# A change to a kernel

A Trainium2 kernel in raw Bass for eight cores. Each change is traced through the code before it is run; then its result is given, and at the end why.

## The inputs

The reference program's inputs, by name, type and shape, before any split over the cores:

~~~text
x: float32 [8, 256, 256]
ctx_2048: float32 [8, 1601, 256]
mask_BxS2_ff1: float32 [8, 1601]
L0_xattn_ln_w: float32 [256]
L0_xattn_ln_b: float32 [256]
L0_xattn_wq: float32 [2048, 256]
L0_xattn_wq_scale: float32 []
L0_xattn_q_in_scale: float32 [256]
L0_xattn_wqx: float32 [2048, 256]
L0_xattn_wqx_scale: float32 []
L0_xattn_qx_in_scale: float32 [256]
L0_xattn_wk: float32 [1024, 256]
L0_xattn_wk_scale: float32 []
L0_xattn_k_in_scale: float32 [256]
L0_xattn_wv: float32 [1024, 256]
L0_xattn_wv_scale: float32 []
L0_xattn_v_in_scale: float32 [256]
L0_xattn_w_kv_x: float32 [2048, 256]
L0_xattn_qln_w: float32 [128]
L0_xattn_qln_b: float32 [128]
L0_xattn_kln_w: float32 [128]
L0_xattn_kln_b: float32 [128]
L0_xattn_qxln_w: float32 [128]
L0_xattn_qxln_b: float32 [128]
L0_xattn_kxln_w: float32 [128]
L0_xattn_kxln_b: float32 [128]
L0_xattn_wproj: float32 [256, 4096]
L0_xattn_proj_w_scale: float32 []
L0_xattn_proj_in_scale: float32 []
L0_xattn_proj_smooth: float32 [4096]
L0_ffn_factors: float32 [8, 256, 256]
L0_ffn_bias: float32 [256]
L1_xattn_Wq: float32 [256, 256]
L1_xattn_bq: float32 [256]
L1_xattn_Wk: float32 [256, 256]
L1_xattn_bk: float32 [256]
L1_xattn_Wv: float32 [256, 256]
L1_xattn_bv: float32 [256]
L1_xattn_Wqf: float32 [64, 16]
L1_xattn_Wkf: float32 [64, 16]
L1_xattn_Wo: float32 [256, 256]
L1_xattn_bo: float32 [256]
L1_ffn_W_syn: float32 [1024, 256]
L1_ffn_b_syn: float32 [1024]
L1_ffn_W_out: float32 [256, 1024]
L1_ffn_b_out: float32 [256]
L1_ffn_gamma: float32 [256]
L1_ffn_beta: float32 [256]
~~~

## The kernel

This version passes the check below. Parts that the changes do not touch are left out, as marked.

~~~python
from contextlib import ExitStack
import concourse.bass as bass
from concourse import mybir
F32 = mybir.dt.float32
BF16 = mybir.dt.bfloat16
F16 = mybir.dt.float16
U16 = mybir.dt.uint16
U32 = mybir.dt.uint32
ALU = mybir.AluOpType
ACT = mybir.ActivationFunctionType
AX = mybir.AxisListType
CORES, P = 8, 128
S, H, T = 256, 256, 1601
NG, HPG, D = 8, 2, 128
ST, KC = S // P, H // P
TT = -(-T // P)
TAIL = T - (TT - 1) * P
CTX_HALVES = [(0, 1024), (1024, T)]
NCH = 2 * NG * HPG
UNITS = 1 + HPG * ST
STEPS = NG * UNITS
TP = TT * P
WCOLS = (2 * HPG + 4) * D
WMAIN, WPROJ = KC * WCOLS, 2 * HPG * H
SEG = [(0, 2 * D), (2 * D, 4 * D), (4 * D, 5 * D), (5 * D, 6 * D), (6 * D, 8 * D)]
IN_BLOCK = [0, 2, 4, 5]
PACKAGES = NG + 2
TOP = 2.0 ** 14
VALUES = 3
TINY = 1e-30
LH, LD, LF = 16, 16, 64
VW = LD + 1
N = 1024
TOPK = int(N * (1.0 - 0.9))
TOPK_ROUNDS = -(-TOPK // 8)
VALUE_BITS = 31
SCALAR_BITS = 23
WARM, BUSY, LAST_ROUNDS = 6, [3, 3, 1, 1, 3], range(5, VALUE_BITS - SCALAR_BITS)
EPS = 1e-5
SCALE = float(D) ** -0.5
ROUND = 1.5 * 2.0 ** 23
FP8_MAX = 448.0
ITEMS = [[[15], [16], [], [0]], [[1], [2], [3], []], [[4], [5], [6], [7]], [[8], [9], [10], [12]], [[], [11], [13], [14]]]
FIRST_ITEMS = {2: [0], 3: [1], 4: [2], 5: [3], 6: [4], 7: [5], 8: [10, 6], 9: [12, 7], 10: [8, 9], 11: [11], 12: [13]}
EXPS_LATE = [0, 2]
OWN = 15
FOR_SELF = 2
LAST_OF_BATCH = {2: 0, 6: 1, 9: 2}
BATCH_A = 8
HALF, TILE = ["half 0", "half 1"], ["tile 0", "tile 1"]
COLS = ["in_blocks", "ln_w", "ln_b", "qln_w", "qxln_w", "kln_w", "kxln_w", "qln_b", "qxln_b", "kln_b", "kxln_b",
        "bq", "bk", "smooth", "s_q", "s_qx", "s_k", "s_v", "s_in", "s_p"]
WIDTH = dict(in_blocks=KC * 6, ln_w=KC, ln_b=KC, bq=KC, bk=KC, smooth=NCH)
def flat(ap):
    return ap.rearrange("p a b -> p (a b)")
def tile_rows(t):
    return P if t < TT - 1 else TAIL
class Seen:
    def __init__(self):
        self.n = {}
    def next(self, sem, by=1):
        self.n[id(sem)] = self.n.get(id(sem), 0) + by
        return self.n[id(sem)]
    def uses(self, sem):
        return self.next(sem) - 1
def build(nc, x, ctx_t, mask, wg, wp, cols, rows, ident_in, gamma, beta, factors, w_small, wf, wsyn, wout, bv_rows, out):
    es = ExitStack()
    with es:
        def sb(name, shape, dt=F32):
            return es.enter_context(nc.sbuf_tensor(name, shape, dt))
        def ps(name, shape):
            return es.enter_context(nc.psum_tensor(name, shape, F32))
        def sem(name):
            return es.enter_context(nc.semaphore(name))
# ... lines 75 to 77 left out
        for c in COLS:
            col[c] = colv[:, at:at + WIDTH.get(c, 1)]
            if c == "qln_w":
                LN_AT = at
            if c == "s_q":
                S_AT = at
# ... lines 84 to 96 left out
        bd_sb = sb("bd_sb", [P, 2, 8 * LF])
# ... lines 98 to 100 left out
        kvbd = sb("kvbd", [P, LH // 2, 2 * VW])
# ... lines 102 to 146 left out
        full_ctx = nat[:, 0:KC * T]
        lkT = xp
        early = pT_cross[:].rearrange("p b t s -> p (b t s)")
        early_x = kx16[:].rearrange("p j a n -> p (j a n)")
# ... lines 151 to 153 left out
        EARLY_LV = 2 * KC * H
        small16 = early[:, 0:EARLY_LV].bitcast(F16).rearrange("p (a m k h) -> p a m k h", a=2, m=2, k=KC)
        lv_end = EARLY_LV + TT * LH * VW
        lv = early[:, EARLY_LV:lv_end].rearrange("p (t h c) -> p t h c", t=TT, h=LH)
        lkfb = [early[:, lv_end + j * N:lv_end + (j + 1) * N] for j in range(2)]
        syn_sb = w16m[0][:].rearrange("p a n -> p (a n)").bitcast(F32).rearrange("p (k n) -> p k n", k=KC)
        wout_sb = w16m[1][:].rearrange("p a n -> p (a n)").bitcast(F32).rearrange("p (c h) -> p c h", h=H)
# ... lines 161 to 169 left out
        lqT = stage[:, :, 0:S]
        big = early
        lqf = big[:, 0:8 * S].rearrange("p (a s) -> p a s", a=8)
        hidT = big[:, 8 * S:16 * S].rearrange("p (a s) -> p a s", a=8)
        z = big[:, 16 * S:16 * S + ST * N].rearrange("p (s n) -> p s n", s=ST)
        zw = xp[:, :, 0:N]
        den = sb("den", [P, ST * LH])
        m8 = sb("m8", [P, 8])
        bound = sb("bound", [P, 1])
        bound_bits = bound[:].bitcast(U16)
        found, found_next = sb("found", [P, 1]), sb("found_next", [P, 1])
        count, step = sb("count", [P, 2]), sb("step", [P, 2])
        compared = [early[:, 24 * S:24 * S + N // 2].bitcast(BF16), pT_self[:].rearrange("p h t s -> p (h t s)")[:, 0:N // 2].bitcast(BF16)]
        yout = xn
        pS = ps("pS", [P, 4, 512])
        pT = [ps(f"pT{i}", [P, 512]) for i in range(2)]
        pO = ps("pO", [P, 512])
        pM = ps("pM", [P, 512])
        pS_all = pS[:, :, :].rearrange("p a b -> p (a b)")
        early_in, small_in, late_in = sem("early_in"), sem("small_in"), sem("late_in")
        ctx_in = [sem(f"ctx_in{k}") for k in range(KC)]
        bd_in, mask_in, syn_in, fac_in, raw_in, out_sent = sem("bd_in"), sem("mask_in"), sem("syn_in"), sem("fac_in"), sem("raw_in"), sem("out_sent")
        NEARLY, NLATE = 3, 7
        pool_ok = sem("pool_ok")
        s_full, sc_full, s_free = sem("s_full"), sem("sc_full"), sem("s_free")
        t_full, t_free = [sem(f"t{i}_full") for i in range(2)], [sem(f"t{i}_free") for i in range(2)]
        kv_full, lv_full, o_full, r_full, o_free = sem("kv_full"), sem("lv_full"), sem("o_full"), sem("r_full"), sem("o_free")
        m_full, p_full, m_free, x_free = sem("m_full"), sem("p_full"), sem("m_free"), sem("x_free")
        xvar_ready, xrstd_ready, xn_ready = sem("xvar_ready"), sem("xrstd_ready"), sem("xn_ready")
        xT_ready, xs_ready, fm_ready, xq_ready = sem("xT_ready"), sem("xs_ready"), sem("fm_ready"), sem("xq_ready")
        ctx_scaled, ctx_hi, ctx_ready = sem("ctx_scaled"), sem("ctx_hi"), sem("ctx_ready")
        small_ready, lscale_ready, ln16_ready = sem("small_ready"), sem("lscale_ready"), sem("ln16_ready")
        lk_ready, lkf_ready, lkf_used, lv_ready = sem("lk_ready"), sem("lkf_ready"), sem("lkf_used"), sem("lv_ready")
        w_scaled, w_hi, w_made, w_used = sem("w_scaled"), sem("w_hi"), sem("w_made"), sem("w_used")
        nat_in, var_ready, norm_ready = sem("nat_in"), sem("var_ready"), sem("norm_ready")
        staged, lo_made = sem("staged"), sem("lo_made")
        max_ready, exp_done, p_ready = sem("max_ready"), sem("exp_done"), sem("p_ready")
        fq_in, fq_ready, cat_ready = sem("fq_in"), sem("fq_ready"), sem("cat_ready")
        diag_ready = sem("diag_ready")
        abs_ready, abs_scaled, fac_ready = sem("abs_ready"), sem("abs_scaled"), sem("fac_ready")
        tern_made, syn_ready, wout_ready = sem("tern_made"), sem("syn_ready"), sem("wout_ready")
        lq_ready, lqf_ready, kvbd_ready, att_ready = sem("lq_ready"), sem("lqf_ready"), sem("kvbd_ready"), sem("att_ready")
        z_full, hid_ready, hidT_ready, out_ready = sem("z_full"), sem("hid_ready"), sem("hidT_ready"), sem("out_ready")
        keys_ready, counted, bound_ready, round_done = sem("keys_ready"), sem("counted"), sem("bound_ready"), sem("round_done")
        y_full = sem("y_full")
        def operand(j, n):
            if n < 13:
                lo, w = [(0, 512), (512, 512), (1024, 256)][n - 10]
                return [qk16[:, j, a, lo:lo + w] for a in range(2)], w
            lo, w = 512 * (n - 13), 512 if n < 16 else P
            return [kx16[:, j, a, lo:lo + w] for a in range(2)], w
        def chunks(u):
            return [(0, 4), (4, 8)] if u == 0 else [(lo, min(lo + 4, TT)) for lo in range(0, TT, 4)]
        def turned(u, c):
            if u == 0:
                return pT[c % 2][:], flat(pT_self[:, c])
            lo, hi = chunks(u)[c]
            m, s = tile_rows(hi - 1), (u - 1) % 2
            return (pT[c % 2][0:m, 0:(hi - lo) * P].rearrange("p (t s) -> p t s", s=P),
                    pT_cross[0:m, (u - 1) // 2, lo:hi, s * P:s * P + P])
        def turned_by_vector(c):
            return c == 1
        def outputs_at(U):
            g, r = divmod(U, UNITS)
            if r == 3 and g < NG:
                return [(g, 0, None, 0), (g, 1, None, 1)]
            if r == 4 and g < NG:
                return [(g, 2, HALF[0] if g < NG - 1 else None, 1)]
            if g == NG:
                return [(g - 1, 3, TILE[0], 1), (g - 1, 3, TILE[1], 1)] if r == 0 else []
            if r < 3 and g > 0:
                return [[(g - 1, 2, HALF[1], 1)], [(g - 1, 3, HALF[0], 1)], [(g - 1, 3, HALF[1], 1)]][r]
            return []
        def items_at(U, slot):
            G, r = divmod(U, UNITS)
            left = [(n, 0) for n in range(14, OWN)] if U == 0 and slot == 0 else []
            return left + [(n, g) for n in ITEMS[r][slot] for g in [G if n >= OWN else G + 1] if g < NG]
        def first_items(t):
            return FIRST_ITEMS.get(t, [])
        def item_bank(slot, n):
            return (pS[:, 3, :], x_free) if slot == 2 or n in (14, 15) else (pM[:], m_free)
        def finished_at(U, late):
            return [(g, h) for g, h, part, after in outputs_at(U) if part not in (HALF[0], TILE[0]) and after == late]
        def weight_parts(j, p):
            parts = []
            if p < NG:
                raw_, w_ = [a.rearrange("p (k n) -> p k n", k=KC) for a in (wraw[:, 0:WMAIN], w16m[j][:, 0, :])]
                wl_ = w16m[j][:, 1, :].rearrange("p (k n) -> p k n", k=KC)
                for k in range(KC):
                    for c in range(4):
                        lo, hi = SEG[c]
                        b = 6 * k + IN_BLOCK[c]
                        parts.append((raw_[:, k, lo:hi], comb[:, j, b:b + 1], w_[:, k, lo:hi], wl_[:, k, lo:hi]))
                lo, hi = SEG[4]
                parts.append((raw_[:, :, lo:hi], rec[:, j, 1:2], w_[:, :, lo:hi], wl_[:, :, lo:hi]))
            if p >= 2:
                parts.append((wraw[:, WMAIN:], rec[:, j, 2:3], w16p[j][:, 0, :], w16p[j][:, 1, :]))
            return parts
# ... lines 268 to 270 left out
            def load_package(p):
                if p:
                    sp_.wait_ge(w_made, p)
                if p < NG:
                    sp_.dma_start(wraw[:, 0:WMAIN], wg[p]).then_inc(raw_in, 16)
                if p >= 2:
                    sp_.dma_start(wraw[:, WMAIN:], wp[p - 2]).then_inc(raw_in, 16)
# ... lines 278 to 306 left out
            def x_rsqrt(s0=0, s1=ST):
                pool.wait_ge(xvar_ready, seen.next(xvar_ready))
                pool.tensor_tensor(vare[:, s0:s1], mv[:, s0:s1, 1], eps_col[:, s0:s1], ALU.add)
                pool.drain()
                pool.tensor_tensor(rstd[:, s0:s1], vare[:, s0:s1], half_col[:, s0:s1], ALU.pow).then_inc(xrstd_ready, 1)
            def normalise(batch):
                rows_, stats, n = [(nat[:, 0:ST * 5 * D].rearrange("p (r d) -> p r d", d=D), mv_q, ST * 5),
                                   (kn[:, 0:BATCH_A], mv_k[:, 0:BATCH_A], BATCH_A),
                                   (kn[:, BATCH_A:TT], mv_k[:, BATCH_A:TT], TT - BATCH_A)][batch]
                pool.wait_ge(var_ready, seen.next(var_ready))
                pool.tensor_tensor(vare_n[:, 0:n], stats[:, 0:n, 1], eps_col[:, 0:n], ALU.add)
                pool.drain()
                pool.tensor_tensor(rstd_n[:, 0:n], vare_n[:, 0:n], half_col[:, 0:n], ALU.pow)
                pool.tensor_tensor(rows_, rows_, stats[:, :, 0].unsqueeze(2).to_broadcast([P, n, D]), ALU.subtract)
                pool.drain()
                pool.tensor_tensor(rows_, rows_, rstd_n[:, 0:n].unsqueeze(2).to_broadcast([P, n, D]), ALU.mult).then_inc(norm_ready, 1)
            def low_part(j, n):
                pool.wait_ge(staged, seen.next(staged))
                k = seen.n[id(staged)] - 1
                o, w = operand(j, n)
                pool.tensor_tensor(o[1], stage[:, k % 2, 0:w], o[0], ALU.subtract).then_inc(lo_made, 1)
            def round_outputs():
                k = seen.next(fq_ready) - 1
                g, h = divmod(k, 4)
                pool.wait_ge(fq_ready, k + 1)
                pool.tensor_tensor(fsum[:], fbf[:, k % 2, :], fm[:, k % 2, :], ALU.add)
                pool.drain()
                pool.tensor_tensor(catT[:, g % 2, h, :], fsum[:], fm[:, k % 2, :], ALU.subtract).then_inc(cat_ready, 1)
                pool.drain()
            def ternary_less(w, which):
                pool.wait_ge(tern_made, which + 1)
                for half in range(2):
                    pool.tensor_tensor(tern[which][half], tern[which][half], w[:, half * N:half * N + N], ALU.subtract)
                pool.drain()
            def straight_through(w, which, done):
                for half in range(2):
                    part = w[:, half * N:half * N + N]
                    pool.tensor_tensor(part, part, tern[which][half], ALU.add)
                pool.drain().then_inc(done, 1)
# ... lines 346 to 440 left out
        def _(act):
            seen = Seen()
            def copy(o, i, scale=1.0):
                return act.activation(o, i, ACT.Copy, scale=scale)
# ... lines 445 to 475 left out
            def exps(U):
                u, b = U % UNITS, U % 2
                act.wait_ge(max_ready, U + 1)
                if u == 0:
                    for v in range(4):
                        i = act.activation(xp[:, b, v * S:v * S + S], pS_all[:, v * S:v * S + S], ACT.Exp, bias=nmx[:, b, v:v + 1],
                                           scale=expscale[:, 0:1], accum_out=rsum[:, b, v:v + 1])
                else:
                    i = act.activation(xp[:, b, 0:T], pS_all[:, 0:T], ACT.Exp, bias=nmx[:, b, 0:1],
                                       scale=expscale[:, 1:2], accum_out=rsum[:, b, 0:1])
                i.then_inc(s_free, 1)
                act.drain().then_inc(exp_done, 1)
            def take_turned(U, which):
                u = U % UNITS
                for c in range(len(chunks(u))):
                    if c // 2 == which:
                        full = seen.next(t_full[c % 2])
                        if not turned_by_vector(c):
                            src, dst = turned(u, c)
                            act.wait_ge(t_full[c % 2], full)
                            copy(dst, src).then_inc(t_free[c % 2], 1)
            def outputs(U, late):
                for g, h in finished_at(U, late):
                    k = seen.next(o_full) - 1
                    act.wait_ge(o_full, k + 1)
                    if k >= 2:
                        act.wait_ge(fq_ready, k - 1)
                    if h < 2:
                        copy(fq[:, k % 2, :], pO[:, 0:S], cat_scale[:, g, h:h + 1]).then_inc(o_free, 1)
                    else:
                        copy(fraw[:, k % 2, :], pO[:, 0:S], cat_scale[:, g, h:h + 1])
                    act.drain().then_inc(fq_in, 1)
            def ternary(w, which, stages):
                scale, inverse = [absum[:, c:c + 1] for c in (which, 2 + which)]
                work = [(ACT.Identity, dict(scale=inverse, bias=round_cols[:, 0:1])), (ACT.Identity, dict(bias=round_cols[:, 1:2])),
                        (ACT.Sign, {}), (ACT.Copy, dict(scale=scale))]
                for n in stages:
                    func, kw = work[n]
                    for half in range(2):
                        dst = tern[which][half]
                        act.activation(dst, dst if n else w[:, half * N:half * N + N], func, **kw)
                    act.drain()
                if stages[-1] == len(work) - 1:
                    act.sem_inc(tern_made, 1)
            def x_transposed():
                for s in range(ST):
                    act.wait_ge(t_full[s], seen.next(t_full[s]))
                    copy(xT[:, :, s * P:s * P + P], pT[s][:, 0:KC * P].rearrange("p (k s) -> p k s", k=KC)).then_inc(t_free[s], 1)
                    act.drain().then_inc(xT_ready, 1)
            act.wait_ge(pool_ok, 1)
            for h in range(8):
                act.dma_start(bd_sb[LD * h:LD * h + LD, :, LF * h:LF * h + LF], wf).then_inc(bd_in, 16)
            act.wait_ge(early_in, 16 * NEARLY)
            act.wait_ge(t_full[0], seen.next(t_full[0]))
            for k in range(KC):
                i = act.activation(xT[:, k, :], pT[0][:, k * S:k * S + S], ACT.Identity, bias=col["ln_b"][:, k:k + 1], scale=col["ln_w"][:, k:k + 1])
            i.then_inc(t_free[0], 1)
            act.drain()
            act.wait_ge(ctx_scaled, 1)
            for lo, hi in CTX_HALVES:
                for k in range(KC):
                    i = copy(ctx16[:, 0, k, lo:hi], full_ctx[:, k * T + lo:k * T + hi], cinv[:, 1:2])
                i.then_inc(ctx_hi, 1)
            act.wait_ge(lscale_ready, 1)
            for c in range(4):
                for k in range(KC):
                    b = 6 * k + IN_BLOCK[c]
                    i = copy(xs[:, c, k * S:k * S + S], xT[:, k, :], inv_in[:, b:b + 1])
                i.then_inc(xs_ready, 1)
            for c in range(4):
                act.wait_ge(s_full, seen.next(s_full))
                w = min(512, T - 512 * c)
                for o in range(KC):
                    i = act.activation(lkT[:, o, 512 * c:512 * c + w], pS[:, 2 * (c % 2) + o, 0:w], ACT.Identity,
                                       bias=col["bk"][:, o:o + 1], scale=lscale[:, 0:1])
                i.then_inc(s_free, 1)
                act.drain().then_inc(lk_ready, 1)
                if c == 1:
                    act.wait_ge(w_scaled, 1)
                    for src, scale, hi, lo in weight_parts(0, 0)[:4]:
                        copy(hi, src, scale)
            for t in range(TT + 2):
                if t < TT:
                    m = tile_rows(t)
                    if t >= 2:
                        act.wait_ge(lkf_used, t - 1)
                    for o in range(KC):
                        act.wait_ge(t_full[o], seen.next(t_full[o]))
                        act.activation(lkfb[t % 2][0:m, 512 * o:512 * o + 512], pT[o][0:m, :], ACT.Relu).then_inc(t_free[o], 1)
                    act.drain().then_inc(lkf_ready, 1)
                if t == 0:
                    for src, scale, hi, lo in weight_parts(0, 0)[4:]:
                        i = copy(hi, src, scale)
                    i.then_inc(w_hi, 1)
                if t == 8:
                    act.wait_ge(ln16_ready, 1)
                for n in first_items(t):
                    item(n, 0)
            for U in range(STEPS + 1):
                G, r = divmod(U, UNITS)
                turns = 0 < U <= STEPS
                for n, g in items_at(U, 0):
                    item(n, g, 0)
                outputs(U, 0)
                if turns:
                    take_turned(U - 1, 0)
                if U < STEPS and r not in EXPS_LATE:
                    exps(U)
                for n, g in items_at(U, 1):
                    item(n, g, 1)
                if U < STEPS and r in EXPS_LATE:
                    exps(U)
                if U == STEPS:
                    take_turned(U - 1, 1)
                    act.wait_ge(abs_scaled, 1)
                    ternary(flat(syn_sb), 0, range(2))
# ... lines 592 to 609 left out
            for o in range(KC):
                act.wait_ge(s_full, seen.next(s_full))
                act.activation(lqT[:, o, :], pS[:, 2 + o, 0:S], ACT.Identity, bias=col["bq"][:, o:o + 1]).then_inc(s_free, 1)
                act.drain().then_inc(lq_ready, 1)
            for o in range(KC):
                act.wait_ge(s_full, seen.next(s_full))
                act.activation(flat(lqf[:, 4 * o:4 * o + 4, :]), flat(pS[:, 2 * o:2 * o + 2, :]), ACT.Relu).then_inc(s_free, 1)
                act.drain().then_inc(lqf_ready, 1)
            ternary(flat(wout_sb), 1, [2])
# ... lines 619 to 626 left out
            for f in range(4):
                act.wait_ge(t_full[f % 2], seen.next(t_full[f % 2]))
                s = 1 - f // 2
                act.activation(hidT[:, 4 * (f % 2):4 * (f % 2) + 4, s * P:s * P + P],
                               pT[f % 2][:].rearrange("p (c s) -> p c s", c=4), ACT.Relu).then_inc(t_free[f % 2], 1)
                act.drain().then_inc(hidT_ready, 1)
        @block.tensor
        def _(pe):
            seen = Seen()
            turned_at = {}
            def reuse(free):
                before = seen.uses(free)
                if before:
                    pe.wait_ge(free, before)
            def product(o, pairs, first=True, last=True, lax=False):
                for n, (a, b) in enumerate(pairs):
                    i = pe.matmul(o, a, b, start=first and n == 0, stop=last and n == len(pairs) - 1, skip_group_check=lax)
                return i
            def three(a, b):
                return [(a[0], b[0]), (a[1], b[0]), (a[0], b[1])]
            def turn_x(src):
                reuse(t_free[0])
                for k in range(KC):
                    for s in range(ST):
                        i = pe.transpose(pT[0][:, k * S + s * P:k * S + s * P + P], src[:, s, k * P:k * P + P], ident[:])
                i.then_inc(t_full[0], 1)
            def item(n, G, slot=0, in_use=False):
                w = w16m[G % 2][:].rearrange("p a (k n) -> p a k n", k=KC)
                def tokens(s, c, lo, hi, o):
                    return product(o, [(xq[:, c, k, s * P:s * P + P], w[:, a, k, lo:hi]) for k in range(KC) for a in range(2)])
# ... lines 657 to 661 left out
                if in_use:
                    pe.wait_ge(s_free, seen.n[id(s_free)])
                reuse(free)
                if n < 2:
# ... lines 666 to 690 left out
            def scores(U):
# ... lines 692 to 702 left out
                else:
                    v = u - 1
                    for c in range(4):
                        w = min(512, T - 512 * c)
                        if c == 3:
                            pe.wait_ge(x_free, seen.n[id(x_free)])
                        i = product(pS[:, c, 0:w], three([qk16[:, j, a, 2 * S + v * P:2 * S + v * P + P] for a in range(2)],
                                                         [kx16[:, j, a, 512 * c:512 * c + w] for a in range(2)]))
                i.then_inc(sc_full, 1)
            def turn(U, which):
# ... lines 713 to 717 left out
                for c, (lo, hi) in enumerate(chunks(u)):
                    if c // 2 != which:
                        continue
                    reuse(t_free[c % 2])
                    for t in range(lo, hi):
                        at = (2 * c + t % 2) * S + (t % 4) // 2 * P if u == 0 else t * P
                        m = P if u == 0 else tile_rows(t)
                        i = pe.transpose(pT[c % 2][0:m, (t - lo) * P:(t - lo) * P + P], xp[:, b, at:at + m], ident[:])
                    i.then_inc(t_full[c % 2], 1)
                    turned_at[U, c % 2] = seen.n[id(t_free[c % 2])]
            def outputs(U, late):
                for g, h, part, after in outputs_at(U):
# ... lines 730 to 733 left out
                    if part != HALF[1]:
                        for U_ in units:
                            for b in range(2):
                                pe.wait_ge(t_free[b], turned_at[U_, b])
                    if part not in (HALF[1], TILE[1]):
                        reuse(o_free)
                    if h < 2:
                        i = product(pO[:, 0:S], [(v32[:, g % VALUES, TT + t, :], pT_self[:, h, t, :]) for t in range(ST)])
                    else:
# ... lines 743 to 746 left out
                        if part not in (HALF[0], TILE[0]):
                            pe.wait_ge(diag_ready, 2 * HPG * g + 2 * (h - 2) + ST)
                            for s in range(ST):
                                i = pe.matmul(pO[:, S + s * P:S + s * P + P], ones[:], diag[:, 2 * (h - 2) + s, :], start=True, stop=True,
                                              skip_group_check=True)
                    if part not in (HALF[0], TILE[0]):
                        i.then_inc(o_full, 1)
            def project(g):
                pe.wait_ge(cat_ready, 4 * (g + 1))
                pe.wait_ge(w_made, g + 3)
                reuse(m_free)
                wp_ = w16p[g % 2][:].rearrange("p a (c h) -> p a c h", h=H)
                for s in range(ST):
                    i = product(pM[:, s * H:s * H + H], [(catT[:, g % 2, c, s * P:s * P + P], wp_[:, a, c, :])
                                                         for c in range(2 * HPG) for a in range(2)])
                i.then_inc(p_full, 1)
            def stay_busy(n, bank=None, free=s_free):
                if id(free) in seen.n:
                    pe.wait_ge(free, seen.n[id(free)])
                for _ in range(n):
                    pe.matmul(pS[:, 3, :] if bank is None else bank, ident[:], bd_sb[:, 1, :], start=True, stop=True)
            def turn_tiles(ready):
                for s in range(ST):
                    pe.wait_ge(ready, seen.next(ready))
                    reuse(t_free[s])
                    for k in range(KC):
                        i = pe.transpose(pT[s][:, k * P:k * P + P], xn[:, s, k * P:k * P + P], ident[:])
                    i.then_inc(t_full[s], 1)
            def by_tokens(weights):
                for s in range(ST):
                    pe.wait_ge(xT_ready, seen.next(xT_ready))
                    bank, free = [(pO, o_free), (pM, m_free)][s]
                    reuse(free)
                    product(bank[:, 0:H], [(xT[:, k, s * P:s * P + P], weights[:, k, :]) for k in range(KC)]).then_inc(r_full, 1)
            pe.wait_ge(early_in, 16 * NEARLY)
            pe.wait_ge(pool_ok, 1)
            pe.wait_ge(xn_ready, seen.next(xn_ready))
            turn_x(xn)
            pe.wait_ge(bd_in, 16 * 8)
            stay_busy(WARM)
            pe.wait_ge(small_ready, 1)
            for c in range(4):
                if seen.next(s_free) > 2:
                    pe.wait_ge(s_free, c - 1)
                n = min(512, T - 512 * c)
                pe.wait_ge(ctx_ready, 1 if 512 * c + n <= CTX_HALVES[0][1] else 2)
                for o in range(KC):
                    i = product(pS[:, 2 * (c % 2) + o, 0:n], [ab for k in range(KC) for ab in three(
                        [small16[:, a, 0, k, o * P:o * P + P] for a in range(2)], [ctx16[:, a, k, 512 * c:512 * c + n] for a in range(2)])])
                i.then_inc(s_full, 1)
            def features(t):
                m = tile_rows(t)
                pe.wait_ge(lk_ready, t // 4 + 1)
                for o in range(KC):
                    reuse(t_free[o])
                    pe.matmul(pT[o][0:m, :], lkT[:, o, t * P:t * P + m], bd_sb[:, 1, :], start=True, stop=True).then_inc(t_full[o], 1)
                reuse(o_free)
                i = product(pO[0:m, 0:H], [ab for k in range(KC) for ab in three(
                    [ctx16[:, a, k, t * P:t * P + m] for a in range(2)], [small16[:, a, 1, k, :] for a in range(2)])])
                i.then_inc(lv_full, 1)
            def key_values(t):
                m = tile_rows(t)
                pe.wait_ge(lkf_ready, t + 1)
                pe.wait_ge(lv_ready, t + 1)
                if t == 0:
                    pe.wait_ge(s_free, 4)
                    reuse(x_free)
                for p in range(LH // 2):
                    i = pe.matmul(pS[:, 3, p * 2 * VW:(p + 1) * 2 * VW], lkfb[t % 2][0:m, p * P:p * P + P], lv[0:m, t, 2 * p:2 * p + 2, :],
                                  start=(t == 0 and p == 0), stop=(t == TT - 1 and p == 7), skip_group_check=True)
                if t == TT - 1:
                    i.then_inc(kv_full, 1)
                pe.drain().then_inc(lkf_used, 1)
            for t in range(TT + 2):
                if t < TT:
                    features(t)
                for n in first_items(t)[:-1]:
                    item(n, 0)
                if 0 < t <= TT:
                    key_values(t - 1)
                if t in (2, 4):
                    pe.wait_ge(xq_ready, t)
                for n in first_items(t)[-1:]:
                    item(n, 0)
            for U in range(STEPS + 1):
                G, r = divmod(U, UNITS)
                turns = 0 < U <= STEPS
                if U < STEPS:
                    scores(U)
                for n, g in items_at(U, 0):
                    item(n, g, 0)
                outputs(U, 0)
                if turns:
                    turn(U - 1, 0)
                for n, g in items_at(U, 1):
                    item(n, g, 1)
# ... lines 843 to 845 left out
                if U in (0, 2):
                    stay_busy(2, pT[1][:], t_free[1])
                for n, g in items_at(U, 2):
                    item(n, g, 2, in_use=r != 0 and U < STEPS)
# ... lines 850 to 855 left out
                if U == 0:
                    stay_busy(2, pT[1][:], t_free[1])
                if G == NG - 1 and r == 3:
                    pe.wait_ge(abs_ready, 1)
                    reuse(m_free)
                    pe.matmul(pM[:, 0:2], ones[:], absum[:, 4:6], start=True, stop=True).then_inc(p_full, 1)
            project(NG - 2)
            stay_busy(1)
# ... lines 864 to 870 left out
            turn_tiles(xn_ready)
            reuse(s_free)
            seen.next(s_free)
            for s in range(ST):
                pe.wait_ge(xT_ready, seen.next(xT_ready))
                for o in range(KC):
                    i = product(pS[:, 2 + o, s * P:s * P + P], [(small_sb[:, 0, k, o * P:o * P + P], xT[:, k, s * P:s * P + P]) for k in range(KC)])
                    if s == ST - 1:
                        i.then_inc(s_full, 1)
            for p in range(LH // 2):
                if p % 4 == 0:
                    pe.wait_ge(lq_ready, p // 4 + 1)
                    seen.next(s_free)
                i = pe.matmul(pS[:, p // 2, (p % 2) * S:(p % 2) * S + S], bd_sb[:, 0, (p % 4) * P:(p % 4) * P + P], lqT[:, p // 4, :],
                              start=True, stop=True)
                if p % 4 == 3:
                    i.then_inc(s_full, 1)
            stay_busy(BUSY[2], pM[:], m_free)
            pe.wait_ge(kvbd_ready, 1)
            pe.wait_ge(lqf_ready, 2)
            reuse(s_free)
            for s in range(ST):
                for p in range(LH // 2):
# ... lines 894 to 908 left out
            for n, s in enumerate((1, 0)):
# ... lines 910 to 912 left out
                for f in range(2):
                    pe.wait_ge(hid_ready, 2 * n + f + 1)
                    reuse(t_free[f])
                    for c in range(4):
                        i = pe.transpose(pT[f][:, c * P:c * P + P], zw[:, s, (4 * f + c) * P:(4 * f + c + 1) * P], ident[:])
                    i.then_inc(t_full[f], 1)
                pe.wait_ge(wout_ready, 1)
                bank, free = [(pO, o_free), (pM, m_free)][n]
# ... lines 921 to 928 left out
        def _(dve):
            seen = Seen()
            def ts(o, i, s1, op0, s2=None, op1=None):
                if op1 is None:
                    return dve.tensor_scalar(o, i, s1, None, op0)
                return dve.tensor_scalar(o, i, s1, s2, op0, op1)
            def statistics_x(src):
                for s in range(ST):
                    dve.bn_stats(bnst[:, s, :], src[:, s, :])
                dve.drain()
                for s in range(ST):
                    dve.bn_aggr(mv[:, s, :], bnst[:, s, :])
                dve.drain().then_inc(xvar_ready, 1)
            def layernorm(src, dst):
                statistics_x(src)
                apply_x(src, dst)
            def apply_x(src, dst):
                dve.wait_ge(xrstd_ready, seen.next(xrstd_ready))
                for s in range(ST):
                    ts(dst[:, s, :], src[:, s, :], mv[:, s, 0:1], ALU.subtract, rstd[:, s:s + 1], ALU.mult)
                dve.drain()
            def across():
                dve.drain()
                dve.transpose(wturn[:], wmax[:].rearrange("p k c -> p (k c)"))
                dve.drain()
                for q in range(4):
                    dve.tensor_reduce(wquad[:, q:q + 1], wturn[32 * q:32 * q + 32, :], AX.X, ALU.max)
                dve.drain()
                dve.tensor_reduce(wall[:], wquad[:], AX.X, ALU.max)
                dve.drain()
                dve.tensor_copy(wrow[:], wall[:].to_broadcast([32, 32]))
                dve.drain()
                for q in range(4):
                    dve.transpose(wscale[32 * q:32 * q + 32, :, :].rearrange("p k c -> p (k c)"), wrow[:])
                dve.drain()
            def scales(k, n, top, inverse, reciprocal):
                ts(wtop[:, 0:n] if n < 4 else lnmax[:, 0:n], wscale[:, k % 4, 0:n], TINY, ALU.max)
                dve.drain()
                ts(inverse, wtop[:, 0:n] if n < 4 else lnmax[:, 0:n], 1.0 / top, ALU.mult)
                dve.drain()
                dve.reciprocal(reciprocal, inverse)
                dve.drain()
# ... lines 971 to 984 left out
            def raw_loads(p):
                return sum((q < NG) + (q >= 2) for q in range(p + 1))
# ... lines 987 to 1016 left out
            def statistics(batch):
                rows_, st, m_ = [([qn[:, s, h, :] for s in range(ST) for h in range(5)], bnst_q, mv_q),
                                 ([kn[:, t, :] for t in range(BATCH_A)], bnst_k[:, 0:BATCH_A], mv_k[:, 0:BATCH_A]),
                                 ([kn[:, t, :] for t in range(BATCH_A, TT)], bnst_k[:, BATCH_A:TT], mv_k[:, BATCH_A:TT])][batch]
                dve.wait_ge(nat_in, seen.next(nat_in))
                for r, row_ in enumerate(rows_):
                    dve.bn_stats(st[:, r, :], row_)
                dve.drain()
                for r in range(len(rows_)):
                    i = dve.bn_aggr(m_[:, r, :], st[:, r, :])
                i.then_inc(var_ready, 1)
            def maxima(U):
                u, b = U % UNITS, U % 2
                n, c = (4, 2) if u == 0 else (1, 3)
                dve.wait_ge(sc_full, U + 1)
                if u == 0:
                    dve.tensor_reduce(mx[:, b, 0:4], pS_all[:, 0:4 * S].rearrange("p (u t) -> p u t", t=S), AX.X, ALU.max)
                else:
                    dve.tensor_reduce(mx[:, b, 0:1], pS_all[:, 0:T], AX.X, ALU.max)
                dve.drain()
                ts(nmx[:, b, 0:n], mx[:, b, 0:n], expscale[:, c:c + 1], ALU.mult).then_inc(max_ready, 1)
# ... lines 1038 to 1052 left out
            def take_turned(U, which):
                u = U % UNITS
                for c in range(len(chunks(u))):
                    if c // 2 == which:
                        full = seen.next(t_full[c % 2])
                        if turned_by_vector(c):
                            src, dst = turned(u, c)
                            dve.wait_ge(t_full[c % 2], full)
                            dve.tensor_copy(dst, src).then_inc(t_free[c % 2], 1)
            def exponents(dst, src):
                ts(dst.bitcast(U16), src.bitcast(U16), 0x7F80, ALU.bitwise_and)
                dve.drain()
                return ts(dst, dst, 2.0 ** -6, ALU.max, 1.5 * 2.0 ** 20, ALU.mult)
            def quantise(U, late):
                for g, h in finished_at(U, late):
                    k = seen.next(fq_in) - 1
                    dve.wait_ge(fq_in, k + 1)
                    if h >= 2:
                        dve.tensor_tensor(fq[:, k % 2, :], pO[:, S:2 * S], fraw[:, k % 2, :], ALU.mult).then_inc(o_free, 1)
                        dve.drain()
                    if k >= 2:
                        dve.wait_ge(cat_ready, k - 1)
                    ts(fbf[:, k % 2, :], fq[:, k % 2, :], FP8_MAX, ALU.min, -FP8_MAX, ALU.max)
                    dve.drain()
                    exponents(fm[:, k % 2, :], fbf[:, k % 2, :]).then_inc(fq_ready, 1)
            def accumulate(g):
                dve.wait_ge(p_full, seen.next(p_full))
                for s in range(ST):
                    i = dve.scalar_tensor_tensor(out=xres[:, 0, s, :], in0=pM[:, s * H:s * H + H], scalar=proj_scale[:, g:g + 1],
                                                 in1=xres[:, 0, s, :], op0=ALU.mult, op1=ALU.add)
                i.then_inc(m_free, 1)
# ... lines 1084 to 1087 left out
            def context_maxima(k):
                dve.wait_ge(ctx_in[k], 16)
                dve.tensor_reduce(wmax[:, 0, 6 + k:7 + k], full_ctx[:, k * T:k * T + T], AX.X, ALU.max, apply_absolute_value=True)
# ... lines 1091 to 1121 left out
            dve.memset(nat[64:P, (ST * 5 + TT - 1) * D:(ST * 5 + TT) * D], 0.0)
            dve.memset(lv[:, :, :, LD:VW], 1.0)
            def fp8_tokens(c):
                dve.wait_ge(xs_ready, c + 1)
                ts(xs[:, c, :], xs[:, c, :], FP8_MAX, ALU.min, -FP8_MAX, ALU.max)
                dve.drain()
                exponents(fm0[:, c, :], xs[:, c, :])
                dve.drain().then_inc(fm_ready, 1)
# ... lines 1130 to 1156 left out
            def linear_values(t):
                m = tile_rows(t)
                dve.wait_ge(lv_full, t + 1)
                dve.scalar_tensor_tensor(out=lv[0:m, t, :, 0:LD], in0=pO[0:m, 0:H].rearrange("p (h c) -> p h c", h=LH),
                                         scalar=lscale[0:m, 1:2], in1=bvv[0:m, :].rearrange("p (h c) -> p h c", h=LH),
                                         op0=ALU.mult, op1=ALU.add).then_inc(o_free, 1)
                dve.drain()
                ts(lv[0:m, t, :, :], lv[0:m, t, :, :], mask_sb[0:m, t:t + 1], ALU.mult).then_inc(lv_ready, 1)
            for c in range(4):
                fp8_tokens(c)
            dve.wait_ge(mask_in, 32)
            linear_values(0)
            linear_values(1)
            split_weights(0, hi_by_scalar=True)
            linear_values(2)
            key_scales()
            for t in range(3, TT):
                linear_values(t)
                if t == 4:
                    block_maxima(1, 4)
                    across()
                if t == 5:
                    package_scales(1, 4)
                    statistics(0)
                if t in (6, 7, 8):
                    split_weights(1, t - 6)
                if t == 9:
                    statistics(1)
                if t == 11:
                    block_maxima(2, 5)
                    across()
                if t == 12:
                    statistics(2)
            seen.next(t_full[1], TT)
            dve.wait_ge(kv_full, 1)
            kvp = pS[:, 3, 0:LH // 2 * 2 * VW].rearrange("p (a c) -> p a c", a=LH // 2)
            dve.tensor_copy(kvbd[0:LF, :, 0:VW], kvp[0:LF, :, 0:VW])
            dve.tensor_copy(kvbd[LF:P, :, VW:2 * VW], kvp[LF:P, :, VW:2 * VW]).then_inc(x_free, 1)
            dve.drain().then_inc(kvbd_ready, 1)
            for U in range(STEPS + 1):
                G, r = divmod(U, UNITS)
                more = G + 1 < NG
                turns = 0 < U <= STEPS
                if U < STEPS:
                    maxima(U)
                if turns:
                    take_turned(U - 1, 0)
                quantise(U, 0)
                if r == 0 and G < NG:
                    package_scales(G + 2, G + 5)
                if r == 4 and G + 3 < PACKAGES:
                    block_maxima(G + 3, G + 6)
                    across()
                if r == 0 and G < NG:
                    split_weights(G + 2, 0)
                if U == 2:
                    statistics(0)
                if U < STEPS:
                    probabilities(U)
                if turns:
                    take_turned(U - 1, 1)
                if 1 <= r < 3 and G < NG:
                    split_weights(G + 2, r)
                if 1 <= r <= 3 and more and U != 1:
                    statistics(r - 1)
# ... lines 1222 to 1232 left out
            def normed(src, s):
                dve.bn_stats(bnst[:, s, :], src[:, s, :])
                dve.drain()
                dve.bn_aggr(mv[:, s, :], bnst[:, s, :])
                dve.drain().then_inc(xvar_ready, 1)
            def apply_norm(src):
                for s in range(ST):
                    dve.wait_ge(xrstd_ready, seen.next(xrstd_ready))
                    ts(xn[:, s, :], src[:, s, :], mv[:, s, 0:1], ALU.subtract, rstd[:, s:s + 1], ALU.mult)
                    dve.drain().then_inc(xn_ready, 1)
            def add_rows(dst, src, rows_):
                for s in range(ST):
                    dve.tensor_tensor(dst[:, s, :], src[:, s, :], rows_[:], ALU.add)
                dve.drain()
            def residual(dst, src):
                for s in range(ST):
                    bank, free = [(pO, o_free), (pM, m_free)][s]
                    dve.wait_ge(r_full, seen.next(r_full))
                    dve.tensor_tensor(xres[:, dst, s, :], bank[:, 0:H], xres[:, src, s, :], ALU.add).then_inc(free, 1)
                    dve.drain()
                    normed(xres[:, dst], s)
                apply_norm(xres[:, dst])
# ... lines 1255 to 1266 left out
            for s in range(ST):
                dve.wait_ge(sc_full, STEPS + 1 + s)
                num = pS[:, s, 0:LH * VW].rearrange("p (h c) -> p h c", h=LH)
                ts(den_[:, s, :], num[:, :, LD], 1e-8, ALU.add)
                dve.drain()
# ... lines 1272 to 1275 left out
                if s == ST - 1:
                    i.then_inc(s_free, 1)
                dve.drain().then_inc(att_ready, 1)
            residual(2, 1)
            add_rows(xres[:, 1, :, :], xn, b_out_rows)
            def biased(s):
                dve.wait_ge(z_full, s + 1)
                i = dve.tensor_tensor(z[:, s, :], flat(pS[:, 2 * s:2 * s + 2, :]), b_syn_rows[:], ALU.add)
                if s == ST - 1:
                    i.then_inc(s_free, 1)
                dve.drain()
            def hidden(s, least):
                for f in range(2):
                    lo, hi = f * N // 2, (f + 1) * N // 2
                    dve.scalar_tensor_tensor(out=zw[:, s, lo:hi], in0=z[:, s, lo:hi], scalar=least, in1=z[:, s, lo:hi],
                                             op0=ALU.is_ge, op1=ALU.mult).then_inc(hid_ready, 1)
# ... lines 1292 to 1328 left out
def kernel(**inputs):
# ... lines 1330 to 1336 left out
    def feature_major(w):
        return w.T.reshape(-1, P, w.shape[0]).transpose(1, 0, 2)
    def group_cols(w, g, heads):
        return feature_major(w[g * heads * D:(g + 1) * heads * D])
    def column(a):
        a = a.reshape(-1)
        return np.broadcast_to(a, (P,))[:, None] if a.size == 1 else a.reshape(-1, P).T
# ... lines 1344 to 1369 left out
    args = {k: nc.dram_tensor(k, a.shape, mybir.dt.from_np(a.dtype), kind="ExternalInput").ap() for k, a in per_core[0].items()}
    build(nc, out=nc.dram_tensor("out", (S, H), F32, kind="ExternalOutput").ap(), **args)
# ... lines 1372 to 1374 left out
~~~

## The check

Each version is built for the chip and then run in the instruction-level simulator with its race detector on. The run must end, and the outputs must be finite and agree with the reference within bounds. A version can fail by a data race, a semaphore race, a deadlock, NaN or inf, wrong values, a read of memory that it has not written, or a refusal by the build. The simulator fills memory that was never written with NaN and refuses most reads of bytes that still belong to an earlier tile. The race detector takes semaphore waits and drains, with what follows from them, as order. Queue order serves between TensorE's matmuls and transposes, except in the row-tile case below; on another engine it does not order a compute instruction's write after an earlier compute instruction's read, whatever the distance. It also counts as data races, when nothing orders them, two engines on one PSUM bank and 32-partition quadrant, reads included; two matmuls from different row tiles of one tiling mode into one bank and quadrant; and two Pool instructions in which different Q7 cores both read or both write the same 16 partitions, the cores being counted from each operand's start partition. A wait on an engine's compute instruction covers its earlier compute instructions. Most reads of SBUF or PSUM bytes last written under another tensor's name are refused, padding included.

## Change 1, to the kernel above

~~~diff
--- before.py
+++ after.py
@@ -194,6 +194,7 @@
         s_full, sc_full, s_free = sem("s_full"), sem("sc_full"), sem("s_free")
         t_full, t_free = [sem(f"t{i}_full") for i in range(2)], [sem(f"t{i}_free") for i in range(2)]
         kv_full, lv_full, o_full, r_full, o_free = sem("kv_full"), sem("lv_full"), sem("o_full"), sem("r_full"), sem("o_free")
+        f_full, f_free = sem("f_full"), sem("f_free")
         m_full, p_full, m_free, x_free = sem("m_full"), sem("p_full"), sem("m_free"), sem("x_free")
         xvar_ready, xrstd_ready, xn_ready = sem("xvar_ready"), sem("xrstd_ready"), sem("xn_ready")
         xT_ready, xs_ready, fm_ready, xq_ready = sem("xT_ready"), sem("xs_ready"), sem("fm_ready"), sem("xq_ready")
@@ -559,9 +560,9 @@
                     m = tile_rows(t)
                     if t >= 2:
                         act.wait_ge(lkf_used, t - 1)
-                    for o in range(KC):
-                        act.wait_ge(t_full[o], seen.next(t_full[o]))
-                        act.activation(lkfb[t % 2][0:m, 512 * o:512 * o + 512], pT[o][0:m, :], ACT.Relu).then_inc(t_free[o], 1)
+                    act.wait_ge(f_full, t + 1)
+                    act.activation(lkfb[t % 2][0:m, :].rearrange("p (o r n) -> p r o n", o=KC, r=4),
+                                   pS[0:m, :, 0:S].rearrange("p r (o n) -> p r o n", o=KC), ACT.Relu).then_inc(f_free, 1)
                     act.drain().then_inc(lkf_ready, 1)
                 if t == 0:
                     for src, scale, hi, lo in weight_parts(0, 0)[4:]:
@@ -796,10 +797,15 @@
                 i.then_inc(s_full, 1)
             def features(t):
                 m = tile_rows(t)
-                pe.wait_ge(lk_ready, t // 4 + 1)
+                if t == 0:
+                    pe.wait_ge(lk_ready, 4)
+                else:
+                    pe.wait_ge(f_free, t)
                 for o in range(KC):
-                    reuse(t_free[o])
-                    pe.matmul(pT[o][0:m, :], lkT[:, o, t * P:t * P + m], bd_sb[:, 1, :], start=True, stop=True).then_inc(t_full[o], 1)
+                    for r in range(4):
+                        i = pe.matmul(pS[0:m, r, o * P:o * P + P], lkT[32 * r:32 * r + 32, o, t * P:t * P + m],
+                                      bd_sb[32 * r:32 * r + 32, 1, r * P:r * P + P], start=True, stop=True, skip_group_check=True)
+                i.then_inc(f_full, 1)
                 reuse(o_free)
                 i = product(pO[0:m, 0:H], [ab for k in range(KC) for ab in three(
                     [ctx16[:, a, k, t * P:t * P + m] for a in range(2)], [small16[:, a, 1, k, :] for a in range(2)])])
@@ -809,10 +815,9 @@
                 pe.wait_ge(lkf_ready, t + 1)
                 pe.wait_ge(lv_ready, t + 1)
                 if t == 0:
-                    pe.wait_ge(s_free, 4)
-                    reuse(x_free)
+                    reuse(t_free[0])
                 for p in range(LH // 2):
-                    i = pe.matmul(pS[:, 3, p * 2 * VW:(p + 1) * 2 * VW], lkfb[t % 2][0:m, p * P:p * P + P], lv[0:m, t, 2 * p:2 * p + 2, :],
+                    i = pe.matmul(pT[0][:, p * 2 * VW:(p + 1) * 2 * VW], lkfb[t % 2][0:m, p * P:p * P + P], lv[0:m, t, 2 * p:2 * p + 2, :],
                                   start=(t == 0 and p == 0), stop=(t == TT - 1 and p == 7), skip_group_check=True)
                 if t == TT - 1:
                     i.then_inc(kv_full, 1)
@@ -1187,11 +1192,10 @@
                     across()
                 if t == 12:
                     statistics(2)
-            seen.next(t_full[1], TT)
             dve.wait_ge(kv_full, 1)
-            kvp = pS[:, 3, 0:LH // 2 * 2 * VW].rearrange("p (a c) -> p a c", a=LH // 2)
+            kvp = pT[0][:, 0:LH // 2 * 2 * VW].rearrange("p (a c) -> p a c", a=LH // 2)
             dve.tensor_copy(kvbd[0:LF, :, 0:VW], kvp[0:LF, :, 0:VW])
-            dve.tensor_copy(kvbd[LF:P, :, VW:2 * VW], kvp[LF:P, :, VW:2 * VW]).then_inc(x_free, 1)
+            dve.tensor_copy(kvbd[LF:P, :, VW:2 * VW], kvp[LF:P, :, VW:2 * VW]).then_inc(t_free[0], 1)
             dve.drain().then_inc(kvbd_ready, 1)
             for U in range(STEPS + 1):
                 G, r = divmod(U, UNITS)
~~~

### Trace

1. The hunks in order.
 - New semaphores `f_full`, `f_free`.
 - ACT key-feature step: two Relus from `pT[o]` become one Relu from `pS[0:m, :, 0:S]` into `lkfb[t % 2]`, with `f_full`/`f_free` in place of `t_full[o]`/`t_free[o]`.
 - PE `features`: two K=128 matmuls into `pT[0]`, `pT[1]` become eight K=32 matmuls into pS banks 0 to 3; the start waits become `lk_ready` 4 or `f_free` t.
 - PE `key_values`: the accumulator moves from pS bank 3 to `pT[0]`; waits on `s_free` 4 and `x_free` become `reuse(t_free[0])`.
 - DVE: `seen.next(t_full[1], TT)` goes; `kvp` reads `pT[0]`, and the second copy increments `t_free[0]` instead of `x_free`.

2. Is the block product the same? `bd_sb` gets `wf` at rows 16h and columns 64h, h = 0..7. Rows 32r..32r+31 hold heads 2r and 2r+1, whose columns are 128r..128r+127, exactly `r * P:r * P + P`. For r=3 that is rows 96..127, columns 384..511. The omitted products had zero factors outside the blocks, so nothing is lost provided the fill is zero; the fill lines are left out, but the later linear-query product takes the same tensor as block diagonal.

3. Does the layout reach `lkfb` correctly? The output of (o, r) lies in bank r, columns 128o..128o+127. The read view is `p r o n`. The write view of `(o r n)` puts it at 512o + 128r + n, where the former `512 * o` write put column 128r+n. Both views are m by 4 by 2 by 128: a partition and three free dims, 1024 elements, fp32. One ACT instruction across four banks has company in `exps`, which reads `pS_all[:, 0:T]`.

4. Row tiles: do two different ones meet in one bank? Row tile r writes only bank r, for o=0 and again for o=1. The order r=0,1,2,3,0,1,2,3 never puts tile r into another bank. The second start in a bank clears bits over the 2 KiB bank but keeps data, as the Trainium skill's PSUM page states, and neither product accumulates. Operand starts are 0/32/64/96 on both sides, the positions the TensorE page lists for row tiling. The skill does not say anything against fp32 there; a small doubt remains with the builder. Output rows are 128, or 65 at t=12, from partition 0.

5. Does `f_full` on the last matmul alone cover tiles 0 to 2? MATMULs complete in program order by the TensorE page, which calls one increment on the last tile sound, and the check counts a wait on an engine's compute instruction as covering its earlier compute instructions. ACT's wait on t+1 therefore covers all eight.

6. First trip on pS. The projection loop uses banks 2*(c%2)+o; ACT's reads for c=3 touch banks 2 and 3, followed by `act.drain().then_inc(lk_ready, 1)`, making 4. PE waits for 4 before its first row-tile write. That orders ACT's reads and, through `s_full`, PE's own full-array writes, including the WARM writes in bank 3. For t=1 PE waits `f_free` 1, for t=6 it waits 6, for t=12 it waits 12: each time ACT has read the preceding tile.

7. Can waiting for `lk_ready` 4 make a cycle? ACT waits `w_scaled` 1 after c=1. The increment is in unprinted DVE lines. In the passing version `features(1)` needed `t_free[o]` from ACT's Relu at t=0, which follows that wait, so DVE's `linear_values(1)` already had to come after `w_scaled`. Between the `fp8_tokens` loop and `linear_values(1)` stand only `mask_in` and `linear_values(0)`, and none of these printed lines increments it. The `fp8_tokens` body has `xs_ready` and `fm_ready` alone. So it comes earlier on DVE's queue, and does not need `features(0)`. PE's own projections need `s_free` c-1, not features: c=3 needs 2, given before the `w_scaled` wait. No cycle.

8. Steady loop. `features(t+1)` needs Relu t; Relu t needs `lkf_used` t-1, given by `key_values(t-2)` in PE iteration t-1. ACT items of iteration t-1 have PE partners in iteration t-1, before `features(t+1)`. The old single-buffered pT had this same dependency, and the loop advances through t=12 and on to `key_values(12)` at iteration 13.

9. The accumulator in `pT[0]`. `turn_x` makes PE's count of `t_free[0]` 1; `reuse` in `key_values(0)` makes it 2 and waits for 1, which ACT increments after reading `pT[0]` into `xT`. Columns reach 8*34 = 272 of 512. Only t=0, p=0 starts, so later pairs overwrite on clear bits and then add. Features no longer touch this bank. First items have n at most 13, so `item_bank` gives pM; the rest of `item` is partly left out.

10. After the loop, DVE waits `kv_full`, copies both halves from `pT[0]`, and the second copy brings `t_free[0]` to 2. The first `turn` reuses with count 3 and waits for 2. `turned_at` then records 3, which ACT's copy supplies. ACT's count of `t_full[0]` is 1 after `turn_x`, and `turn` raises it to 2: they agree. Increment order is forced: ACT, then DVE behind `kv_full`, then ACT behind `t_full`, so no wait can be met by the wrong one.

11. `t_full[1]` and `t_free[1]` now begin the main loop at 0. The removed 13 matched 13 removed increments, so DVE's first wait for c=1 is 1. PE's `stay_busy(2, pT[1][:], t_free[1])` at U=0 finds no entry and skips its wait; nothing has read `pT[1]` before that, and the later transposes follow on the same queue in full-array mode. Each `turned` source is written by its own transposes, 65 rows at t=12, so no byte lacks a write.

12. `x_free` lost one use and one increment together. Is `seen.n[id(x_free)]` defined at U=1? Items 14 and 15 at U=0, slot 0, both take bank 3 with `reuse(x_free)`, giving 2. Item 14 now has no `x_free` wait; bank 3's last reader was ACT's Relu of t=12. PE waited `lkf_ready` 13 in `key_values(12)`, set after ACT's drain, which closes it. The same wait protects scores(0) on banks 0 and 1, though part of `scores` is left out. DVE no longer reads pS there.

13. Dropping `s_free` 4 in `key_values` leaves PE's count at 4 and the four increments intact, so later waits keep their numbers. `lkT` is last read at t=12 under `f_full` 13, which ACT passes before any `exps` overwrites `xp`. `lkfb` still has `lkf_used`. Two more semaphores stay below the 256 on the core, of which some are reserved.

14. Nothing found leads to a failure. The riskiest new access is the row-tiled write into the four pS banks; it is closed by bank index r equal to row tile r, `pe.wait_ge(lk_ready, 4)` and `pe.wait_ge(f_free, t)`, and on leaving by `lkf_ready` 13. The leftover risk is a builder rule on fp32 row tiles or a count in unprinted lines. The forecast is a pass.

Verdict before the run: it passes the check (chance of passing: 87 in 100).

### Result

The version passed the check. It also gave the right result on a Trainium2 chip.

## Why change 1 passed

A near version failed with a data race:

~~~text
PsumBankConflict: PSUM bank conflict (core 0): Activation READ(pS) and the earlier PE WRITE(pS) both use PSUM bank 0, partitions 0-31, and nothing orders them: the earlier instruction is PE instruction #77 and engine Activation is only synchronized with PE instructions through #66.
Prior Instruction I-2287 :  PE Matmult out=[dt.float32@pS_set+384:[[2048, 128], [1, 128]]] in=[dt.float32@bd_sb_set+512:[[1024, 32], [1, 128]], dt.float32@xp_set+1792:[[3328, 32], [1, 128]]] start_tensor_calc=True stop_tensor_calc=True tile_size=(32, 128) tile_position=(0, 0) 
[cut]
~~~

From that version to this one:

~~~diff
--- before.py
+++ after.py
@@ -563,5 +563,5 @@
                     act.wait_ge(f_full, t + 1)
                     act.activation(lkfb[t % 2][0:m, :].rearrange("p (o r n) -> p r o n", o=KC, r=4),
-                                   pS[0:m, :, (t % 2) * S:(t % 2) * S + S].rearrange("p r (o n) -> p r o n", o=KC), ACT.Relu).then_inc(f_free, 1)
+                                   pS[0:m, :, 0:S].rearrange("p r (o n) -> p r o n", o=KC), ACT.Relu).then_inc(f_free, 1)
                     act.drain().then_inc(lkf_ready, 1)
                 if t == 0:
@@ -798,11 +798,11 @@
             def features(t):
                 m = tile_rows(t)
-                if t < 2:
+                if t == 0:
                     pe.wait_ge(lk_ready, 4)
                 else:
-                    pe.wait_ge(f_free, t - 1)
+                    pe.wait_ge(f_free, t)
                 for o in range(KC):
                     for r in range(4):
-                        i = pe.matmul(pS[0:m, r, (t % 2) * S + o * P:(t % 2) * S + o * P + P], lkT[32 * r:32 * r + 32, o, t * P:t * P + m],
+                        i = pe.matmul(pS[0:m, r, o * P:o * P + P], lkT[32 * r:32 * r + 32, o, t * P:t * P + m],
                                       bd_sb[32 * r:32 * r + 32, 1, r * P:r * P + P], start=True, stop=True, skip_group_check=True)
                 i.then_inc(f_full, 1)
~~~

The riskiest place is the reuse of pS banks 0 to 3 between PE and ACT. `features(t)` writes row tile r into bank r, and one Relu then reads all four banks. `pe.wait_ge(f_free, t)` keeps `features(t)` back until Relu t-1 is done; `pe.wait_ge(lk_ready, 4)` keeps `features(0)` back until ACT has read the last key projection out of banks 2 and 3.

The near version alternated halves of the same banks by `(t % 2) * S` and waited only for `f_free` t-1, with no `f_free` wait at t=1. Its message fits the t=1, o=1, r=0 matmul: 384 = 256 + 128 in pS, and 1792 = 1664 + 128 in `xp`, the memory of `lkT`. The ACT read is the Relu of t=0, which takes columns 0 to 255 of bank 0: from PE #66, the last matmul of `features(0)` and the one that `f_full` 1 covers, the six matmuls into `pO` and the first five row-tile matmuls of `features(1)` lead to #77. The bytes are disjoint, but the bank and quadrant are the same. The Trainium skill's PSUM page says such a pair collides at different addresses too, and the stated check counts it as a race.

Row tiles stay apart because bank index equals row tile. The skill's TensorE page has MATMULs end in order, so `f_full` on the last covers all eight. The accumulator in `pT[0]` has `reuse(t_free[0])`, `kv_full` and DVE's increment. The chip result was right as well.

The trace in hindsight. The forecast was right. Step 6 decided it, with its `f_free` counts 1, 6 and 12 and the first wait for `lk_ready` 4; step 4 closed row tiles against each other, and step 5 the one `f_full` for all eight. Step 6 did not spell out that the whole bank, not only the bytes, is what the wait protects. Step 2 rested on the unprinted zero fill of `bd_sb`, step 7 partly on the unprinted `w_scaled` increment, steps 9 and 12 on the partly printed `item` and `scores`. The run settles that the builder accepts fp32 row tiles and that the omitted products were zero within the bounds; the chip run confirms the result there.

To carry over. When a PSUM result moves into shared banks with double buffering by column halves, check the reader's wait per bank and quadrant, since disjoint columns of one bank still collide. With row tiles, also check that no bank and quadrant receives two different ones of one tiling mode with nothing to order them.
